# A change to a kernel

A Trainium2 kernel in Tile for eight cores. Each change is traced through the code before it is run; then its result is given, and at the end why.

## The inputs

From the reference program:

~~~python
kernel_name = 'mk_sandwich_d2_jaxref_r8_5852d9'
~~~

The reference program's inputs, by name, type and shape, before any split over the cores:

~~~text
L0_attn_x: bfloat16 [4, 512, 256]
L0_attn_Wq: bfloat16 [256, 2048]
L0_attn_Wk: bfloat16 [256, 2048]
L0_attn_Wv: bfloat16 [256, 2048]
L0_attn_Wo: bfloat16 [2048, 256]
L0_attn_betas: bfloat16 [1, 16, 1, 128]
L0_ffn_router_w: bfloat16 [8, 256]
L0_ffn_w_gate_up: bfloat16 [8, 256, 1024]
L0_ffn_w_down: bfloat16 [8, 512, 256]
L0_ffn_shared_gate_up: bfloat16 [256, 1024]
L0_ffn_shared_down: bfloat16 [512, 256]
L1_attn_Wq: bfloat16 [256, 256]
L1_attn_Wk: bfloat16 [256, 256]
L1_attn_Wv: bfloat16 [256, 256]
L1_attn_Wo: bfloat16 [256, 256]
L1_ffn_weight: bfloat16 [256, 256]
L1_ffn_scale_weight: bfloat16 [256]
L1_ffn_bias: bfloat16 [256]
~~~

## The kernel

This version passes the check below. Parts that the changes do not touch are left out, as marked.

~~~python
import contextlib
import ml_dtypes
import numpy as np
import concourse.bass as bass
import concourse.tile as tile
from concourse import mybir
F32 = mybir.dt.float32
BF16 = mybir.dt.bfloat16
F16 = mybir.dt.float16
ALU = mybir.AluOpType
ACTF = mybir.ActivationFunctionType
AX = mybir.AxisListType
PSUM = bass.MemoryType.PSUM
NH = 8
EPS = 1e-5
# ... lines 16 to 18 left out
    ab = ("core_a", "core_b")
    return {
        "L0_attn_x": (ab, None, None),
        "L0_attn_Wq": (None, "hbm"),
        "L0_attn_Wk": (None, "hbm"),
        "L0_attn_Wv": (None, "hbm"),
        "L0_attn_betas": (None, "hbm", None, None),
    }
def _consts():
    ident = np.eye(128, dtype=np.float32)
    p = np.arange(128)
    t = np.arange(64)
    mask = np.where(t[None, :] <= (p % 64)[:, None], 0.0, NEG).astype(np.float32)
    mask8 = np.tile(mask, (1, 8))
    ind = np.zeros((128, 4, 8), np.float32)
    for tt in range(4):
        for j in range(8):
            ind[:, tt, j] = ((tt * 128 + p) // 64 < j)
    cb = np.concatenate([ident, mask8, ind.reshape(128, 32)], axis=1).astype(ml_dtypes.bfloat16)
    tri = (p[:, None] < p[None, :]).astype(np.float32)
    base = np.tile(np.arange(512, dtype=np.float32)[None, :], (128, 1))
    ch = np.concatenate([ident, base, tri, np.ones((128, 128))], axis=1).astype(np.float16)
    return cb, ch
def kernel(tc: tile.TileContext, ins: dict, outs: list) -> None:
    nc = tc.nc
    out = outs[0]
    v, s, g, pe = nc.vector, nc.scalar, nc.gpsimd, nc.tensor
    cb_np, ch_np = _consts()
    cbd = nc.inline_tensor(cb_np)
    chd = nc.inline_tensor(ch_np)
    with tc.sbuf_pool(name="persist", bufs=1) as P, tc.sbuf_pool(name="small", bufs=4) as S, contextlib.ExitStack() as LATE, contextlib.ExitStack() as ATT:
        A = ATT.enter_context(tc.sbuf_pool(name="attn", bufs=1))
        W = ATT.enter_context(tc.sbuf_pool(name="work", bufs=2))
        x_sb = A.tile([128, 4, 256], BF16, name="x_sb")
        xsrc = ins["L0_attn_x"][0].rearrange("(t p) d -> p t d", p=128)
        nc.sync.dma_start(out=x_sb[:, 0:2, :], in_=xsrc[:, 0:2, :])
        nc.scalar.dma_start(out=x_sb[:, 2:4, :], in_=xsrc[:, 2:4, :])
        ch = P.tile([128, 128 + 512 + 256], F16, name="ch")
        nc.sync.dma_start(out=ch[:], in_=chd[:, :])
        cb = P.tile([128, 128 + 512 + 32], BF16, name="cb")
        ident16 = ch[:, 0:128]
        iota512 = ch[:, 128:640]
        tri16 = ch[:, 640:768]
        ones16 = ch[:, 768:896]
        identb = cb[:, 0:128]
        maskb = cb[:, 128:640]
        indb = cb[:, 640:672].rearrange("p (t j) -> p t j", t=4)
        def ldw(n, shape, src, pool=None, tag=None, bufs=None):
            kw = dict(tag=tag, bufs=bufs) if tag else {}
            w = (pool or P).tile(shape, BF16, name=n, **kw)
            nc.sync.dma_start(out=w[:], in_=src)
            return w
        pk2 = lambda a: a.rearrange("(p k) n -> p k n", k=2)
        big = dict(tag="w4k", bufs=7)
        wk = ldw("wk", [128, 2, 1024], pk2(ins["L0_attn_Wk"]), **big)
        nc.sync.dma_start(out=cb[:], in_=cbd[:, :])
        wq = ldw("wq", [128, 2, 1024], pk2(ins["L0_attn_Wq"]), **big)
        beta_bc = A.tile([128, 1024], BF16, name="beta_bc")
        bsrc = ins["L0_attn_betas"].rearrange("a h b d -> (a b) (h d)")
        nc.sync.dma_start(out=beta_bc[:], in_=bsrc.broadcast_to([128, 1024]))
        wv = ldw("wv", [128, 2, 1024], pk2(ins["L0_attn_Wv"]), **big)
        half = nc.sync.snap(nc.sync.partition_id() % 2)
        xres = P.tile([128, 2, 256], BF16, name="xres")
        xr = ins["L0_attn_x"][0].rearrange("(t j h r) d -> h t j r d", t=2, j=4, h=2, r=32)
        for t in range(2):
            nc.sync.dma_start(out=xres[:, t, :], in_=xr[bass.ds(half, 1), t].rearrange("a j r d -> (a j) r d"))
        wo = ldw("wo", [128, 16, 256], ins["L0_attn_Wo"].rearrange("(s p) n -> p s n", p=128))
        rw = ldw("rw", [8, 256], ins["L0_ffn_router_w"][:, :])
        sgu = ldw("sgu", [128, 2, 1024], pk2(ins["L0_ffn_shared_gate_up"]))
        sdn = ldw("sdn", [128, 4, 256], ins["L0_ffn_shared_down"].rearrange("(p c) n -> p c n", c=4))
        wgu, wdn = [], []
        def ldgu(e, pool=None, **kw):
            wgu.append(ldw(f"wgu{e}", [128, 2, 1024], pk2(ins["L0_ffn_w_gate_up"][e]), pool, **kw))
        def lddn(e, pool=None):
            wdn.append(ldw(f"wdn{e}", [128, 4, 256], ins["L0_ffn_w_down"][e].rearrange("(p c) n -> p c n", c=4), pool))
        l1w = []
        for i, n in enumerate(("L1_attn_Wk", "L1_attn_Wv", "L1_attn_Wq", "L1_attn_Wo", "L1_ffn_weight")):
            l1w.append(ldw(f"l1w{i}", [128, 2, 256], ins[n].rearrange("(k p) n -> p k n", p=128)))
        scw = P.tile([128, 2], BF16, name="scw")
        nc.sync.dma_start(out=scw[:], in_=ins["L1_ffn_scale_weight"].rearrange("(k p) -> p k", p=128), allow_slow_non_contiguous=True)
# ... lines 99 to 117 stand in the diff
            v.reciprocal(r[:], sd[:])
            return mv, r
# ... lines 120 to 127 stand in the diff
                c2 = S.tile([128, 1], F32, tag=f"cs{t}", name="cs")
                g.tensor_tensor(c2[:], csum[t][:], c[:], ALU.add)
                c = c2
            csum[t] = c
            if last:
                o = S.tile([128, 256], F32, tag="olast", name="olast")
                v.tensor_scalar(o[:], op, r[:], c[:], ALU.mult, ALU.subtract)
                v.tensor_tensor(xout, o[:], xin, ALU.add)
            else:
                v.scalar_tensor_tensor(xout, op, r[:], xin, ALU.mult, ALU.add)
        xnT = P.tile([128, 2, 512], F16, name="xnT")
        attT = P.tile([128, 8, NH, 64], BF16, name="attT")
        x1 = P.tile([128, 2, 256], F32, name="x1")
        xn2 = P.tile([128, 2, 256], F16, name="xn2")
        xn2T = P.tile([128, 2, 256], F16, name="xn2T")
        l1T = [P.tile([128, 2, 256], BF16, name=f"l1T{i}") for i in range(5)]
        rwT = P.tile([128, 2, 8], BF16, name="rwT")
        pgs = [P.tile([128, 512], F16, name=f"pg{t}") for t in range(2)]
        p1s = [P.tile([128, 512], F16, name=f"p1{t}") for t in range(2)]
        ohs = [P.tile([128, 8], F16, name=f"oh{t}") for t in range(2)]
        with (
# ... lines 149 to 160 stand in the diff
            s.activation(dummy[:], r[:], ACTF.Exp)
            qT = A.tile([128, NH, 512], BF16, name="qT")
            kT = A.tile([128, NH, 512], BF16, name="kT")
# ... lines 164 to 207 stand in the diff
                    for h in range(NH):
                        c0 = t * 64 + h * 8
                        pe.matmul(dp[:, c0 : c0 + 8], src[:, t, h, :], zb[:, h, :], start=True, stop=True, skip_group_check=True)
# ... lines 211 to 247 stand in the diff
                    nA[j] = A.tile([128, NH, 128], BF16, tag="nA", bufs=3, name="nA")
                for gg in range(2):
                    tiles = {j: PP.tile([128, 4, 128], F32, tag="pp", name="aps") for j in js}
                    for hh in range(4):
                        h = gg * 4 + hh
                        for j in js:
                            q0 = (j % 2) * 64
# ... lines 255 to 290 stand in the diff
                    for a in range(2):
                        c0 = t * 128 + a * 64
                        pe.matmul(sc[a * 64 : a * 64 + 64, h, :], qT[:, h, c0 : c0 + 64], kT[:, h, c0 : c0 + 64], start=False, stop=(h == NH - 1), skip_group_check=True)
                mx = S.tile([128, NH], F32, tag="mx", name="mx")
                v.tensor_reduce(mx[:], sc[:], AX.X, ALU.max)
                d = W.tile([128, NH, 64], F32, tag="d", bufs=1, name="d")
# ... lines 297 to 310 stand in the diff
                        pe.transpose(tp[q0 : q0 + 64, h, :], pn[q0 : q0 + 64, h, :], ident16[q0 : q0 + 64, q0 : q0 + 64])
                v.tensor_copy(pT[:, t], tp[:])
            def qnorm(t):
                for c in range(2):
                    bp = PP.tile([128, 4, 128], F32, tag="pp", name="bp")
# ... lines 316 to 347 stand in the diff
                v.tensor_copy(lg[:], lp[:])
                m8 = S.tile([128, 8], F32, tag="m8", name="m8")
                v.max(m8[:], lg[:])
                idx = S.tile([128, 8], mybir.dt.uint32, tag="idx", name="idx")
                v.max_index(idx[:], m8[:], lg[:])
                idf = S.tile([128, 1], F32, tag="idf", name="idf")
                v.tensor_copy(idf[:], idx[:, 0:1])
                oh = ohs[t]
                v.tensor_scalar(oh[:], iota512[:, 0:8], idf[:], None, ALU.is_equal)
                gt = S.tile([128, 1], F32, tag="gt", name="gt")
# ... lines 358 to 364 stand in the diff
                junk = S.tile([128, 8], F32, tag="junk", name="junk")
                rank = S.tile([128, 1], F32, tag="rank", name="rank")
                v.scalar_tensor_tensor(junk[:], rp[:], 1.0, oh[:], ALU.mult, ALU.mult, accum_out=rank[:])
                slot = S.tile([128, 1], F32, tag="slot", name="slot")
                v.scalar_tensor_tensor(slot[:], idf[:], 64.0, rank[:], ALU.mult, ALU.add)
# ... lines 370 to 421 stand in the diff
        xsT = P.tile([128, 2, 512], F16, name="xsT")
        sT = P.tile([128, 4, 2, 128], F16, name="sT")
        with (
            tc.tile_pool(name="p3", bufs=2, space=PSUM, reuse_waits="tile") as P3,
            tc.tile_pool(name="p3s", bufs=1, space=PSUM, reuse_waits="tile") as P3S,
        ):
            facc = [P3S.tile([128, 256], F32, name=f"facc{t}") for t in range(2)]
            for t in range(2):
                gp = P3.tile([128, 4, 128], F32, tag="gp", name="gps")
                up = P3.tile([128, 4, 128], F32, tag="up", name="ups")
                for c in range(4):
                    for ps, c0 in ((gp, 0), (up, 512)):
                        for k in range(2):
                            pe.matmul(ps[:, c, :], sgu[:, k, c0 + c : c0 + 512 : 4], xn2T[:, k, t * 128 : (t + 1) * 128], start=(k == 0), stop=(k == 1), skip_group_check=True)
                sg = W.tile([128, 512], BF16, tag="sg", name="sg")
                s.activation(sg[:], gp[:].rearrange("p c n -> p (c n)"), ACTF.Silu)
                hT = W.tile([128, 4, 128], BF16, tag="hT", name="hT")
                v.tensor_tensor(hT[:].rearrange("p c n -> p (c n)"), up[:].rearrange("p c n -> p (c n)"), sg[:], ALU.mult)
                for c in range(4):
                    pe.matmul(facc[t][:], hT[:, c, :], sdn[:, c, :], start=(c == 0), stop=False, skip_group_check=True)
            for k in range(2):
                xp = P3.tile([128, 512], F32, tag=("gp", "up")[k], name="xp")
                for t in range(2):
                    pe.matmul(xp[:], xn2[:, t, k::2], pgs[t][:], start=(t == 0), stop=(t == 1))
                (v.tensor_copy if k else s.copy)(xsT[:, k, :], xp[:])
            tp = P3S.tile([128, 4, 2, 128], F16, tag="tph", name="sTp")
            for i in range(4):
                for t in range(2):
                    pe.transpose(tp[:, i, t, :], p1s[t][:, i * 128 : (i + 1) * 128], ident16)
            v.tensor_copy(sT[:], tp[:])
            for i in range(4):
                gp = P3.tile([128, 512], F32, tag="gp", name="gp")
                up = P3.tile([128, 512], F32, tag="up", name="up")
                for ps, c in ((gp, 0), (up, 512)):
                    for k in range(2):
                        for a in range(2):
                            e = 2 * i + a
                            pe.matmul(ps[a * 64 : a * 64 + 64, :], xsT[:, k, e * 64 : e * 64 + 64], wgu[e][:, k, c : c + 512], start=(k == 0), stop=(k == 1), skip_group_check=True)
                sg = W.tile([128, 512], BF16, tag="sg", name="sg")
                s.activation(sg[:], gp[:], ACTF.Silu)
                hh = W.tile([128, 512], BF16, tag="hh", name="hh")
                v.tensor_tensor(hh[:], up[:], sg[:], ALU.mult)
                tp = P3S.tile([128, 4, 128], BF16, tag="tph", name="tph")
                for c in range(4):
                    pe.transpose(tp[:, c, :], hh[:, c::4], identb)
                hT = W.tile([128, 4, 128], BF16, tag="hT", name="hT")
                v.tensor_copy(hT[:], tp[:])
                op = P3S.tile([128, 256], F32, tag="oe", name="oe")
                for c in range(4):
                    for a in range(2):
                        pe.matmul(op[a * 64 : a * 64 + 64, :], hT[:, c, a * 64 : a * 64 + 64], wdn[2 * i + a][:, c, :], start=(c == 0), stop=(c == 3), skip_group_check=True)
                oe = W.tile([128, 256], BF16, tag="oeb", name="oeb")
                s.copy(oe[:], op[:])
                for t in range(2):
                    pe.matmul(facc[t][:], sT[:, i, t, :], oe[:], start=False, stop=(i == 3), skip_group_check=True)
            s.activation(dummy[:], sg[:, 0:1], ACTF.Sqrt, bias=epst[:], scale=0.0)
            for t in range(2):
                post_ln(facc[t][:], x1[:, t, :], x2[:, t, :], t)
        wkT, wvT, wqT, woT, wfT = l1T
        with tc.tile_pool(name="p4", bufs=1, space=PSUM, reuse_waits="tile") as P4:
            xn3 = W.tile([128, 2, 256], F16, name="xn3")
            xn3T = W.tile([128, 2, 256], F16, name="xn3T")
            def ln_T(src, dst, dstT):
                for t in range(2):
                    mv, r = stats([src[:, t, :]])
                    normalize(dst[:, t, :], src[:, t, :], mv, r, 0)
                    tp = P4.tile([128, 2, 128], F16, tag="tp", name="tp4")
                    for k in range(2):
                        pe.transpose(tp[:, k, :], dst[:, t, k * 128 : (k + 1) * 128], ident16)
                    v.tensor_copy(dstT[:, :, t * 128 : (t + 1) * 128], tp[:])
            ln_T(x2, xn3, xn3T)
            pr = []
            for i, w in enumerate((wkT, wvT, wqT)):
                ps = P4.tile([128, 2, 256], F32, name=f"l1p{i}")
                for m in range(2):
                    for k in range(2):
                        pe.matmul(ps[:, m, :], w[:, k, m * 128 : (m + 1) * 128], xn3T[:, k, :], start=(k == 0), stop=(k == 1), skip_group_check=True)
                pr.append(ps)
            ks = W.tile([128, 2, 256], F32, name="ks")
            kv = W.tile([128, 2, 256], F32, name="kv")
            ones = W.tile([128, 256], F32, name="ones")
            g.memset(ones[:], 1.0)
            cum = W.tile([128, 2, 256], F32, name="cum")
            for m in range(2):
                s.copy(ks[:, m, :], pr[0][:, m, :])
                v.tensor_tensor(kv[:, m, :], ks[:, m, :], pr[1][:, m, :], ALU.mult)
                v.tensor_tensor_scan(cum[:, m, :], ones[:], kv[:, m, :], 0.0, ALU.mult, ALU.add)
            mine = W.tile([128, 2, 8], F32, name="mine")
            v.tensor_copy(mine[:], cum[:].rearrange("p m (j r) -> p m j r", r=32)[:, :, :, 31])
            every = W.tile([128, 8, 16], F32, name="every")
            with tc.collective(replica_groups=[list(range(8))], shared_outs=[every[:]], sems=1) as cc:
                (recv,) = cc.sems
                inc = cc.remote_dma_broadcast_einops(every[:], mine[:].rearrange("p m j -> p (m j)"), remote_sem=recv, repeat="R p f -> S p R f")
# ... lines 515 to 518 left out
            off = W.tile([128, 2, 9], F32, name="off")
            g.memset(off[:], 0.0)
            v.tensor_copy(off[:, :, 1:9], every[:, bass.ds(peer, 1), :].rearrange("p a (m j) -> p (a m) j", m=2))
            tot = W.tile([128, 2, 256], F32, name="tot")
            for m in range(2):
                v.tensor_tensor(
                    tot[:, m, :].rearrange("p (j r) -> p j r", r=32),
                    cum[:, m, :].rearrange("p (j r) -> p j r", r=32),
                    off[:, m, bass.ds(vh, 8)].unsqueeze(2).broadcast_to([128, 8, 32]),
                    ALU.add,
                )
            vhat = W.tile([128, 2, 256], BF16, name="vhat")
            v.scalar_tensor_tensor(vhat[:], tot[:], 1.0 / 32, pr[2][:], ALU.mult, ALU.mult)
            for t in range(2):
# ... lines 533 to 535 left out
                post_ln(op[:], x2[:, t, :], x3[:, t, :], t)
            xn4 = W.tile([128, 2, 256], F16, name="xn4")
            xn4T = W.tile([128, 2, 256], F16, name="xn4T")
            ln_T(x3, xn4, xn4T)
            onesb = W.tile([1, 128], BF16, name="onesb")
            g.memset(onesb[:], 1.0)
            yalls = []
            for t in range(2):
# ... lines 544 to 547 left out
                y = W.tile([128, 256], BF16, name=f"y{t}")
                post_ln(op[:], x3[:, t, :], y[:], t, last=True)
                yalls.append(y)
            yall = [W.tile([128, 8, 256], BF16, name=f"yall{t}", bufs=1) for t in range(2)]
            orr = out.rearrange("b (t j h r) d -> t h b j r d", t=2, j=4, h=2, r=32)
            with tc.collective(replica_groups=[list(range(8))], shared_outs=[yall[0][:], yall[1][:]], sems=2) as cc:
                incs = [cc.remote_dma_broadcast_einops(yall[t][:], yalls[t][:], remote_sem=cc.sems[t], repeat="R p f -> S p R f") for t in range(2)]
# ... lines 555 to 559 left out
~~~

## The check

Each version is built for the chip and then run in the instruction-level simulator with its race detector on. The run must end, and the outputs must be finite and agree with the reference within bounds. A version can fail by a data race, a semaphore race, a deadlock, NaN or inf, wrong values, a read of memory that it has not written, or a refusal by the build. The simulator fills memory that was never written with NaN and refuses most reads of bytes that still belong to an earlier tile. Tile gives a tile its slot at its first write; tiles of one tag take their slots in the order in which the code first writes them, while other ready work may be reordered; a deadlock over slots is found when the kernel is built.

## Change 1, to the kernel above

~~~diff
--- before.py
+++ after.py
@@ -99,19 +99,27 @@
         bias1 = ldw("bias1", [1, 256], ins["L1_ffn_bias"].rearrange("(a n) -> a n", a=1))
         for e in range(4):
             ldgu(e, **big)
-            lddn(e)
+            if e < 3:
+                lddn(e)
         for e in range(4, 7):
             ldgu(e, **big)
         epst = P.tile([128, 1], F32, name="epst")
         v.memset(epst[:], EPS)
+        mhalf = P.tile([128, 1], F32, name="mhalf")
+        v.memset(mhalf[:], -0.5)
         dummy = P.tile([128, 1], F32, name="dummy")
-        def stats(srcs):
+        def stats(srcs, pool=False):
             n = len(srcs)
             mv = S.tile([128, n, 2], F32, tag="mv", name="mv")
             for i, a in enumerate(srcs):
                 st = S.tile([128, 6], F32, tag="st", name="st")
                 v.bn_stats(st[:], a)
                 v.bn_aggr(mv[:, i, :], st[:])
+            if pool:
+                r = S.tile([128, n], F32, tag="rs", name="rs")
+                g.tensor_scalar(r[:], mv[:, :, 1], 1.0, EPS, ALU.mult, ALU.add)
+                g.tensor_tensor(r[:], r[:], mhalf[:], ALU.pow)
+                return mv, r
             sd = S.tile([128, n], F32, tag="sd", name="sd")
             s.activation(sd[:], mv[:, :, 1], ACTF.Sqrt, bias=epst[:])
             r = S.tile([128, n], F32, tag="rs", name="rs")
@@ -120,8 +128,8 @@
         def normalize(dst, src, mv, r, i):
             v.tensor_scalar(dst, src, mv[:, i, 0:1], r[:, i : i + 1], ALU.subtract, ALU.mult)
         csum = [None, None]
-        def post_ln(op, xin, xout, t, last=False):
-            mv, r = stats([op])
+        def post_ln(op, xin, xout, t, last=False, pool=False):
+            mv, r = stats([op], pool)
             c = S.tile([128, 1], F32, tag=f"cs{t}", name="cs")
             g.tensor_tensor(c[:], mv[:, 0, 0:1], r[:], ALU.mult)
             if csum[t] is not None:
@@ -149,12 +157,14 @@
             tc.tile_pool(name="pp", bufs=4, space=PSUM) as PP,
             tc.tile_pool(name="pm", bufs=1, space=PSUM) as PM,
         ):
+            scf = P.tile([128, 2], F32, name="scf")
+            g.tensor_copy(scf[:], scw[:])
             s.activation(dummy[:], epst[:], ACTF.Sqrt)
             for t in range(4):
                 mv, r = stats([x_sb[:, t, :]])
                 xn = W.tile([128, 256], F16, tag="xn", bufs=2, name="xn")
                 normalize(xn[:], x_sb[:, t, :], mv, r, 0)
-                tp = PM.tile([128, 2, 128], F16, tag="tp", name="tp")
+                tp = PM.tile([128, 2, 128], F16, tag="tp", bufs=2, name="tp")
                 for k in range(2):
                     pe.transpose(tp[:, k, :], xn[:, k::2], ident16)
                 s.copy(xnT[:, :, t * 128 : (t + 1) * 128], tp[:])
@@ -164,44 +174,62 @@
             sk = A.tile([128, 4, NH, 128], BF16, name="sk")
             sqT = A.tile([128, 4, NH, 128], BF16, name="sqT")
             skT = A.tile([128, 4, NH, 128], BF16, name="skT")
+            vb = A.tile([128, 4, 1024], BF16, name="vb")
+            vd = A.tile([128, 4, 1024], BF16, name="vd")
             zb = A.tile([128, NH, 8], BF16, name="zb")
+            pT = A.tile([128, 4, NH, 64], F16, name="pT")
+            rk = A.tile([128, 4, NH], F32, name="rk")
+            nrk = A.tile([128, 4, NH], F32, name="nrk")
+            rqb = A.tile([128, 4, NH], BF16, name="rqb")
+            rq = A.tile([128, 4, NH], F32, name="rq")
+            obetab = A.tile([128, 1024], BF16, name="obetab")
+            betab = beta_bc
+            memp = [PM.tile([128, 4, 128], F32, name=f"memp{i}") for i in range(2)]
+            mems, nsk, nA = [None] * 8, [None] * 4, [None] * 8
             t4 = lambda a: a.rearrange("p (t n) -> p t n", t=4)
-            for h in range(NH):
+            def kproj(h):
                 ps = PP.tile([128, 512], F32, tag="pp", name="pk")
                 for k in range(2):
                     pe.matmul(ps[:], wk[:, k, h * 128 : (h + 1) * 128], xnT[:, k, :], start=(k == 0), stop=(k == 1))
                 e = W.tile([128, 512], BF16, tag="e", name="e")
                 s.activation(e[:], ps[:], ACTF.Exp)
+                e1 = W.tile([128, 512], BF16, tag="e1", name="e1")
                 if h % 4 == 3:
                     v.tensor_scalar(kT[:, h, :], ps[:], 1.0, None, ALU.add)
                 else:
                     s.activation(kT[:, h, :], ps[:], ACTF.Identity, bias=1.0)
-                e1 = W.tile([128, 512], BF16, tag="e1", name="e1")
                 v.tensor_scalar(e1[:], e[:], 1.0, None, ALU.min)
                 v.tensor_tensor(skT[:, :, h, :], t4(e1[:]), t4(kT[:, h, :]), ALU.max)
-                tp = PM.tile([128, 4, 128], BF16, tag="tp", name="tpk")
+            def ktrans(h):
+                tp = PM.tile([128, 4, 128], BF16, tag="tp", bufs=2, name="tpk")
                 for t in range(4):
                     pe.transpose(tp[:, t, :], skT[:, t, h, :], identb)
                 v.tensor_copy(sk[:, :, h, :], tp[:])
+            qe = [None] * NH
             def qproj(h):
                 ps = PP.tile([128, 512], F32, tag="pp", name="pq")
                 for k in range(2):
                     pe.matmul(ps[:], wq[:, k, h * 128 : (h + 1) * 128], xnT[:, k, :], start=(k == 0), stop=(k == 1))
-                s.copy(qT[:, h, :], ps[:])
                 e = W.tile([128, 512], BF16, tag="e", name="eq")
                 s.activation(e[:], ps[:], ACTF.Exp)
+                if h % 2:
+                    s.copy(qT[:, h, :], ps[:])
+                else:
+                    v.tensor_copy(qT[:, h, :], ps[:])
                 q1 = W.tile([128, 512], BF16, tag="q1", name="q1")
                 g.tensor_scalar(q1[:], qT[:, h, :], 1.0, 1.0, ALU.mult, ALU.add)
+                qe[h] = (e, q1)
+            def qsig(h):
+                e, q1 = qe[h]
                 e1 = W.tile([128, 512], BF16, tag="e1", name="eq1")
                 v.tensor_scalar(e1[:], e[:], 1.0, None, ALU.min)
                 v.tensor_tensor(sqT[:, :, h, :], t4(q1[:]), t4(e1[:]), ALU.max)
-            qproj(0)
-            zp = PP.tile([128, NH, 8], F32, tag="pp", name="zp")
-            for h in range(NH):
-                for t in range(4):
-                    pe.matmul(zp[:, h, :], sk[:, t, h, :], indb[:, t, :], start=(t == 0), stop=(t == 3), skip_group_check=True)
-            v.tensor_scalar(zb[:], zp[:], 1.0 / 128, None, ALU.add)
-            qproj(1)
+            def zsums():
+                zp = PP.tile([128, NH, 8], F32, tag="pp", name="zp")
+                for h in range(NH):
+                    for t in range(4):
+                        pe.matmul(zp[:, h, :], sk[:, t, h, :], indb[:, t, :], start=(t == 0), stop=(t == 3), skip_group_check=True)
+                v.tensor_scalar(zb[:], zp[:], 1.0 / 128, None, ALU.add)
             def denominators(src, dst):
                 dp = PP.tile([128, 512], F32, tag="pp", name="dp")
                 for t in range(4):
@@ -211,37 +239,19 @@
                 for a in range(2):
                     w = dp[a * 64 : a * 64 + 64, a : a + 264].rearrange("p (t x) -> p t x", x=66)[:, :, 0:64]
                     v.reciprocal(dst[a * 64 : a * 64 + 64, :, :], w.rearrange("p t (h j) -> p t h j", j=8)[:, :, :, 0])
-            rk = A.tile([128, 4, NH], F32, name="rk")
-            denominators(skT, rk)
-            nrk = A.tile([128, 4, NH], F32, name="nrk")
-            v.tensor_scalar(nrk[:], rk[:], -1.0, None, ALU.mult)
-            nsk = [None] * 4
-            def mk_nsk(t):
+            def mk_nsk(t, eng):
                 nsk[t] = A.tile([128, NH, 128], BF16, tag="nsk", bufs=2, name="nsk")
-                (v if t == 1 else g).tensor_tensor(nsk[t][:], sk[:, t], nrk[:, t].unsqueeze(2).broadcast_to([128, NH, 128]), ALU.mult)
-            mk_nsk(0)
-            betab = beta_bc
-            obetab = A.tile([128, 1024], BF16, name="obetab")
-            s.activation(betab[:], beta_bc[:], ACTF.Tanh, scale=0.5)
-            g.tensor_scalar(obetab[:], betab[:], -0.5, 0.5, ALU.mult, ALU.add)
-            g.tensor_scalar(betab[:], betab[:], 0.5, 0.5, ALU.mult, ALU.add)
-            mk_nsk(1)
-            qproj(2)
-            qproj(3)
-            vb, vd = [None] * 4, [None] * 4
-            def vproj(t):
-                vb[t] = A.tile([128, 1024], BF16, tag="vb", bufs=3, name="vb")
-                vd[t] = A.tile([128, 1024], BF16, tag="vd", bufs=3, name="vd")
-                for c in range(2):
-                    cs = slice(c * 512, (c + 1) * 512)
-                    ps = PP.tile([128, 512], F32, tag="pp", name="pv")
-                    for k in range(2):
-                        pe.matmul(ps[:], xnT[:, k, t * 128 : (t + 1) * 128], wv[:, k, cs], start=(k == 0), stop=(k == 1))
-                    vv = W.tile([128, 512], BF16, tag="vv", bufs=3, name="vv")
-                    s.copy(vv[:], ps[:])
-                    v.tensor_tensor(vb[t][:, cs], vv[:], betab[:, cs], ALU.mult)
-                    g.tensor_tensor(vd[t][:, cs], vv[:], obetab[:, cs], ALU.mult)
-            nA = [None] * 8
+                eng.tensor_tensor(nsk[t][:], sk[:, t], nrk[:, t].unsqueeze(2).broadcast_to([128, NH, 128]), ALU.mult)
+            vvs = {}
+            def vproj(t, c):
+                cs = slice(c * 512, (c + 1) * 512)
+                ps = PP.tile([128, 512], F32, tag="pp", name="pv")
+                for k in range(2):
+                    pe.matmul(ps[:], xnT[:, k, t * 128 : (t + 1) * 128], wv[:, k, cs], start=(k == 0), stop=(k == 1))
+                vv = W.tile([128, 512], BF16, tag="vv", bufs=3, name="vv")
+                s.copy(vv[:], ps[:])
+                v.tensor_tensor(vb[:, t, cs], vv[:], betab[:, cs], ALU.mult)
+                g.tensor_tensor(vd[:, t, cs], vv[:], obetab[:, cs], ALU.mult)
             def mk_nA(t):
                 js = [j for j in (2 * t, 2 * t + 1) if 1 <= j <= 6]
                 for j in js:
@@ -255,36 +265,19 @@
                             pe.matmul(tiles[j][:, hh, :], sk[q0 : q0 + 64, t, h, :], nsk[t][q0 : q0 + 64, h, :], start=True, stop=True, skip_group_check=True)
                     for j in js:
                         s.copy(nA[j][:, gg * 4 : gg * 4 + 4, :], tiles[j][:])
-            memp = [PM.tile([128, 4, 128], F32, name=f"memp{i}") for i in range(2)]
-            mems = [None] * 8
-            def chain(j):
+            def chain_b(j):
                 t, q0 = j // 2, (j % 2) * 64
                 for h in range(NH):
-                    pe.matmul(memp[h // 4][:, h % 4, :], sk[q0 : q0 + 64, t, h, :], vb[t][q0 : q0 + 64, h * 128 : (h + 1) * 128], start=(j == 0 and h % 4 == 0), stop=False, skip_group_check=True)
+                    pe.matmul(memp[h // 4][:, h % 4, :], sk[q0 : q0 + 64, t, h, :], vb[q0 : q0 + 64, t, h * 128 : (h + 1) * 128], start=(j == 0 and h % 4 == 0), stop=False, skip_group_check=True)
+            def chain_a(j):
                 if j > 0:
                     for h in range(NH):
                         pe.matmul(memp[h // 4][:, h % 4, :], nA[j][:, h, :], mems[j][:, h, :], start=False, stop=False, skip_group_check=True)
                 mems[j + 1] = A.tile([128, NH, 128], BF16, tag="mem", bufs=4, name="mem")
                 s.copy(mems[j + 1][:, 0:4, :], memp[0][:])
                 v.tensor_copy(mems[j + 1][:, 4:8, :], memp[1][:])
-            vproj(0)
-            mk_nA(0)
-            qproj(4)
-            chain(0)
-            qproj(5)
-            vproj(1)
-            mk_nsk(2)
-            mk_nA(1)
-            qproj(6)
-            chain(1)
-            qproj(7)
-            rqb = A.tile([128, 4, NH], BF16, name="rqb")
-            rq = A.tile([128, 4, NH], F32, name="rq")
-            denominators(sqT, rq)
-            v.tensor_copy(rqb[:], rq[:])
-            pT = A.tile([128, 4, NH, 64], F16, name="pT")
-            rsl = []
-            def softmax(t):
+            sms = [None] * 4
+            def soft_a(t):
                 sc = PP.tile([128, NH, 64], F32, tag="pp", name="sc")
                 pe.matmul(sc[:].rearrange("p h n -> p (h n)"), identb, maskb, start=True, stop=False, skip_group_check=True)
                 for h in range(NH):
@@ -297,14 +290,19 @@
                 v.tensor_tensor(d[:], sc[:], mx[:].unsqueeze(2).broadcast_to([128, NH, 64]), ALU.subtract)
                 ex = W.tile([128, NH, 64], F32, tag="ex", bufs=1, name="ex")
                 s.activation(ex[:], d[:], ACTF.Exp, scale=QSCALE)
+                sms[t] = ex
+            def soft_b(t):
+                ex = sms[t]
                 sm = S.tile([128, NH], F32, tag="sm", name="sm")
                 v.tensor_reduce(sm[:], ex[:], AX.X, ALU.add)
                 rs = S.tile([128, NH], F32, tag="rsm", name="rsm")
                 v.reciprocal(rs[:], sm[:])
-                rsl[:] = [rs[:, 0:1]]
                 pn = W.tile([128, NH, 64], F16, tag="pn", name="pn")
                 g.tensor_tensor(pn[:], ex[:], rs[:].unsqueeze(2).broadcast_to([128, NH, 64]), ALU.mult)
-                tp = PM.tile([128, NH, 64], F16, tag="tp", name="tpp")
+                sms[t] = pn
+            def soft_c(t):
+                pn = sms[t]
+                tp = PM.tile([128, NH, 64], F16, tag="tp", bufs=2, name="tpp")
                 for h in range(NH):
                     for a in range(2):
                         q0 = a * 64
@@ -316,32 +314,34 @@
                     for i in range(4):
                         pe.matmul(bp[:, i, :], rqb[:, t, 4 * c + i : 4 * c + i + 1].broadcast_to([128, 128]), identb, start=True, stop=True, skip_group_check=True)
                     v.tensor_tensor(sqT[:, t, 4 * c : 4 * c + 4, :], sqT[:, t, 4 * c : 4 * c + 4, :], bp[:], ALU.mult)
-            def att(j):
+            aps = [None] * 8
+            def att_d(j):
                 t, q0 = j // 2, (j % 2) * 64
-                ap_ = PP.tile([128, NH, 64], F32, tag="pp", name="attp")
+                aps[j] = PP.tile([128, NH, 64], F32, tag="pp", name="attp")
                 for h in range(NH):
-                    pe.matmul(ap_[:, h, :], vd[t][q0 : q0 + 64, h * 128 : (h + 1) * 128], pT[q0 : q0 + 64, t, h, :], start=(h == 0), stop=(j == 0), skip_group_check=True)
+                    pe.matmul(aps[j][:, h, :], vd[q0 : q0 + 64, t, h * 128 : (h + 1) * 128], pT[q0 : q0 + 64, t, h, :], start=(h == 0), stop=(j == 0), skip_group_check=True)
+            def att_m(j):
+                t, q0 = j // 2, (j % 2) * 64
                 if j > 0:
                     for h in range(NH):
-                        pe.matmul(ap_[:, h, :], mems[j][:, h, :], sqT[:, t, h, q0 : q0 + 64], start=False, stop=True, skip_group_check=True)
-                s.copy(attT[:, j], ap_[:])
-            tp = PM.tile([128, 2, 8], BF16, tag="tp", name="tpr")
-            for k in range(2):
-                pe.transpose(tp[:, k, :], rw[:, k::2], identb[0:8, 0:8])
-            v.tensor_copy(rwT[:], tp[:])
-            def wo_ln(t):
-                op = PM.tile([128, 256], F32, tag="o", name="op")
+                        pe.matmul(aps[j][:, h, :], mems[j][:, h, :], sqT[:, t, h, q0 : q0 + 64], start=False, stop=True, skip_group_check=True)
+                s.copy(attT[:, j], aps[j][:])
+            def wo_mm(t):
+                op = PM.tile([128, 256], F32, tag="tp", bufs=2, name="op")
                 for sp in range(16):
                     pe.matmul(op[:], attT[:, t * 4 : t * 4 + 4, :, sp::16], wo[:, sp, :], start=(sp == 0), stop=(sp == 15))
-                post_ln(op[:], xres[:, t, :], x1[:, t, :], t)
-                mv, r = stats([x1[:, t, :]])
+                return op
+            def wo_ln(t, op, pool):
+                post_ln(op[:], xres[:, t, :], x1[:, t, :], t, pool=pool)
+                mv, r = stats([x1[:, t, :]], pool=pool)
                 normalize(xn2[:, t, :], x1[:, t, :], mv, r, 0)
-                tp = PM.tile([128, 2, 128], F16, tag="tp", name="tpx")
+                tp = PM.tile([128, 2, 128], F16, tag="tp", bufs=2, name="tpx")
                 for k in range(2):
                     pe.transpose(tp[:, k, :], xn2[:, t, k::2], ident16)
                 v.tensor_copy(xn2T[:, :, t * 128 : (t + 1) * 128], tp[:])
+                return r
             def router(t):
-                lp = PM.tile([128, 8], F32, tag="o", name="lp")
+                lp = PM.tile([128, 8], F32, tag="tp", bufs=2, name="lp")
                 for k in range(2):
                     pe.matmul(lp[:], xn2T[:, k, t * 128 : (t + 1) * 128], rwT[:, k, :], start=(k == 0), stop=(k == 1))
                 lg = S.tile([128, 8], F32, tag="lg", name="lg")
@@ -358,7 +358,7 @@
                 s.activation(gt[:], m8[:, 0:1], ACTF.Tanh, scale=0.5)
                 g2 = S.tile([128, 1], F32, tag="g2", name="g2")
                 g.tensor_scalar(g2[:], gt[:], 0.5, 0.5, ALU.mult, ALU.add)
-                rp = PM.tile([128, 8], F32, tag="o", name="rp")
+                rp = PM.tile([128, 8], F32, tag="tp", bufs=2, name="rp")
                 pe.matmul(rp[:], tri16, oh[:], start=True, stop=(t == 0))
                 if t == 1:
                     pe.matmul(rp[:], ones16, ohs[0][:], start=False, stop=True)
@@ -370,52 +370,102 @@
                 valid = S.tile([128, 1], F32, tag="valid", name="valid")
                 v.tensor_scalar(valid[:], rank[:], 64.0, None, ALU.is_lt)
                 v.tensor_scalar(p1s[t][:], iota512, slot[:], valid[:], ALU.is_equal, ALU.mult)
-                g.tensor_scalar(pgs[t][:], p1s[t][:], g2[:], 0.0, ALU.mult, ALU.add)
-            softmax(0)
-            qnorm(0)
-            att(0)
-            att(1)
-            vproj(2)
-            mk_nsk(3)
-            mk_nA(2)
-            softmax(1)
-            chain(2)
-            qnorm(1)
-            chain(3)
-            att(2)
-            att(3)
-            vproj(3)
-            mk_nA(3)
-            softmax(2)
-            chain(4)
-            softmax(3)
-            wo_ln(0)
-            qnorm(2)
-            chain(5)
-            att(4)
-            qnorm(3)
-            chain(6)
-            router(0)
-            att(5)
-            att(6)
-            att(7)
-            scf = S.tile([128, 2], F32, name="scf")
-            g.tensor_copy(scf[:], scw[:])
-            for k in range(2):
-                g.tensor_scalar(l1w[4][:, k, :], l1w[4][:, k, :], scf[:, k : k + 1], 0.0, ALU.mult, ALU.add)
-            wo_ln(1)
-            for i in range(5):
-                tp = PP.tile([128, 2, 256], BF16, tag="pp", name="tpw")
-                for k in range(2):
-                    for kk in range(2):
-                        pe.transpose(tp[:, kk, k * 128 : (k + 1) * 128], l1w[i][:, k, kk * 128 : (kk + 1) * 128], identb)
-                s.copy(l1T[i][:], tp[:])
-            router(1)
+                (v if t else g).tensor_scalar(pgs[t][:], p1s[t][:], g2[:], 0.0, ALU.mult, ALU.add)
+            with tc.manual_schedule():
+                kproj(0)
+                kproj(1)
+                for h in range(NH):
+                    if h + 2 < NH:
+                        kproj(h + 2)
+                    else:
+                        qproj(h + 2 - NH)
+                    ktrans(h)
+                s.activation(betab[:], beta_bc[:], ACTF.Tanh, scale=0.5)
+                g.tensor_scalar(obetab[:], betab[:], -0.5, 0.5, ALU.mult, ALU.add)
+                g.tensor_scalar(betab[:], betab[:], 0.5, 0.5, ALU.mult, ALU.add)
+                qproj(2)
+                zsums()
+                qsig(0)
+                qproj(3)
+                qsig(1)
+                denominators(skT, rk)
+                v.tensor_scalar(nrk[:], rk[:], -1.0, None, ALU.mult)
+                mk_nsk(0, g)
+                qproj(4)
+                qsig(2)
+                qsig(3)
+                vproj(0, 0)
+                mk_nsk(1, v)
+                qproj(5)
+                qsig(4)
+                vproj(0, 1)
+                qproj(6)
+                qsig(5)
+                chain_b(0)
+                mk_nA(0)
+                chain_a(0)
+                qproj(7)
+                qsig(6)
+                vproj(1, 0)
+                qsig(7)
+                soft_a(0)
+                denominators(sqT, rq)
+                v.tensor_copy(rqb[:], rq[:])
+                vproj(1, 1)
+                chain_b(1)
+                chain_a(1)
+                soft_b(0)
+                tp = PM.tile([128, 2, 8], BF16, tag="tp", bufs=2, name="tpr")
+                for k in range(2):
+                    pe.transpose(tp[:, k, :], rw[:, k::2], identb[0:8, 0:8])
+                v.tensor_copy(rwT[:], tp[:])
+                for t in range(4):
+                    if t < 3:
+                        mk_nA(t + 1)
+                        soft_a(t + 1)
+                    if t > 0:
+                        chain_b(2 * t)
+                        chain_a(2 * t)
+                    if t < 2:
+                        vproj(t + 2, 0)
+                    soft_c(t)
+                    if t < 2:
+                        vproj(t + 2, 1)
+                        mk_nsk(t + 2, g)
+                    qnorm(t)
+                    if 0 < t < 3:
+                        chain_b(2 * t + 1)
+                    att_d(2 * t)
+                    att_d(2 * t + 1)
+                    if 0 < t < 3:
+                        chain_a(2 * t + 1)
+                    att_m(2 * t)
+                    att_m(2 * t + 1)
+                    if t < 3:
+                        soft_b(t + 1)
+                    if t == 1:
+                        op0 = wo_mm(0)
+                    if t == 2:
+                        wo_ln(0, op0, True)
+                        router(0)
+                        for k in range(2):
+                            g.tensor_scalar(l1w[4][:, k, :], l1w[4][:, k, :], scf[:, k : k + 1], 0.0, ALU.mult, ALU.add)
+                        s.activation(dummy[:], sms[3][:, 0, 0:1], ACTF.Sqrt)
+                op1 = wo_mm(1)
+                r1 = wo_ln(1, op1, False)
+                s.activation(dummy[:], r1[:], ACTF.Silu)
+                for i in range(5):
+                    tp = PP.tile([128, 2, 256], BF16, tag="pp", name="tpw")
+                    for k in range(2):
+                        for kk in range(2):
+                            pe.transpose(tp[:, kk, k * 128 : (k + 1) * 128], l1w[i][:, k, kk * 128 : (kk + 1) * 128], identb)
+                    s.copy(l1T[i][:], tp[:])
+                router(1)
         ATT.close()
         P = LATE.enter_context(tc.sbuf_pool(name="late", bufs=1, reuse_waits="tile"))
         W = LATE.enter_context(tc.sbuf_pool(name="lwork", bufs=2, reuse_waits="tile"))
         ldgu(7, P)
-        for e in range(4, 8):
+        for e in range(3, 8):
             lddn(e, P)
         x2 = P.tile([128, 2, 256], F32, name="x2")
         x3 = P.tile([128, 2, 256], F32, name="x3")
~~~

### Trace

1. Hunks in order.
   - Loads: `wdn[3]` moves out of `persist`. `mhalf` is added, and `stats` gains a Pool path using `ALU.pow`.
   - `post_ln` gains `pool`.
   - `scf` moves to `persist`. Tag `tp` gets `bufs=2`.
   - `vb`/`vd` become whole [128,4,1024] tiles. `kproj`, `ktrans`, `qproj`, `qsig`, `zsums`, `vproj(t, c)`, `chain_b`/`chain_a`, `soft_a/b/c`, `att_d/att_m` and `wo_mm/wo_ln` are split out.
   - Tag `o` folds into `tp`.
   - `pgs[1]` moves to VectorE.
   - All calls go into `with tc.manual_schedule():`. The late pool loads `wdn` 3 to 7.

2. PSUM banks. `pp` has 4, `tp` has 2, and `memp0` and `memp1` have 1 each: 8 of 8. The largest `tp` tile is [128,4,128] BF16 or [128,256] F32, 1 KiB. Each tile fits one bank, and the removed tag `o` pays for the second `tp`.

3. SBUF. `vb`+`vd` go from 12 KiB to 16 KiB, `wdn[3]` returns 2 KiB, and the new scalars are padded columns. Adding the printed tiles gives about 83 KB for persist, 87 KB for attn, 16 KB for work and about 7 KB for small, near 193 KB. The Trainium skill gives about 208 KiB usable, so space closes with more than 5 KiB over.

4. Are the weights indexed correctly? `lddn` appends 0,1,2 and then `for e in range(3, 8)` appends 3..7 before `wdn[2 * i + a]` is used. Index and expert agree.

5. Pool `stats`. `g.tensor_scalar(r[:], mv[:, :, 1], 1.0, EPS, ...)` reads SBUF `mv`, not PSUM; `bn_stats` on VectorE reads the PSUM `op`. Then `r` to the power `mhalf`, with both [128,1] and `mhalf` memset to -0.5, gives (var+eps)^-0.5, the old value. GpSimd touches no PSUM. The Trainium skill does not say which engines take `pow`.

6. `scf[:]` is written from `scw`, whose DMA is issued before the slot-waiting `wgu4`..`wgu6`. It is read in the t=2 trip. Written before read.

7. The `e` and `q1` tags have two slots, yet `qproj(2)` is written before `qsig(0)`. Does it hang? Live tiles are e(0) and e(1); the `Exp` of q2 on ScalarE needs e(0) released by `qsig(0)` on VectorE. Ahead of it on VectorE are `tensor_copy(qT[2])`, needing only PE, and `zb`, needing PE and earlier `sk` copies. `qsig(0)` itself needs e(0) and q1(0), both earlier on their engines. GpSimd's q1(2) also waits for `qsig(0)`, which does not wait for it. No cycle.
   - `qproj(3)`: `Exp` waits for `qsig(1)`, which needs e(1) and q1(1). Clear.
   - `qproj(4)`: `Exp` waits for `qsig(2)`; VectorE first copies qT[4] from PSUM, needing PE only. Clear.
   - `qproj(5)` on: `qsig(3)` is already ahead. Clear.

   The builder must let one engine wait while others go on; the printed lines do not show how `manual_schedule` is implemented.

8. The `nA` tag has three slots. `mk_nA(0)` makes nA[1] and `mk_nA(1)` makes nA[2],nA[3]. At t=1, `mk_nA(2)` makes nA[4] in the slot freed by `chain_a(1)`, and nA[5] needs nA[2], freed only by `chain_a(2)` later in the text.
   - ScalarE stops at the nA[5] copy of gg=0.
   - PE fills two gg=0 banks and two gg=1 banks, four in all. The score tile of `soft_a(2)` takes the bank freed by the nA[4] copy, already done.
   - `chain_b(2)` and `chain_a(2)` need `vb` and mems[2], produced earlier. PE finishes `chain_a(2)`, nA[2] is released, and ScalarE resumes.

   Per-engine order gives no cycle. A slot rule demanding whole text order would refuse it, and nothing printed states such a rule. At t=2 only nA[6] is made; nA[3] was freed at t=1.

9. `nsk`, two slots: nsk[2] comes after `mk_nA(1)` while nsk[0] was last read in `mk_nA(0)`; nsk[3] follows `mk_nA(2)` and reuses nsk[1], read in `mk_nA(1)`. Clear.

10. `mem`, four slots. mems[5] (t=2) takes mems[1], last read by `att_m(1)` at t=0. mems[6] takes mems[2], read by `att_m(2)` at t=1. mems[7] takes mems[3], read by `att_m(3)` at t=1. Every release precedes.

11. Chain arithmetic. Trips: `chain_b(0)/a(0)` and `b(1)/a(1)` before the loop, 2 and 3 at t=1, 4 and 5 at t=2, 6 at t=3. `chain_b(2t+1)` adds to `memp` early. Does it pollute mems[2t+1]? The copies in `chain_a(2t)` are ahead in the text and read `memp`, so the write must follow them. mems[2t+2] is copied after both parts. At j=0 `start=(j == 0 and h % 4 == 0)` clears each bank once, and later columns find clear bits. Values agree. Between chain_b(0) on rows 0-63 and chain_b(1) on rows 64-127 the copies intervene; later pairs have a full-row `chain_a` and copies between.

12. Attention. `att_d(2t)` and `att_d(2t+1)` hold two `pp` banks until `att_m`. Between them only `memp`, `mem` and `nA` are used. `att_d` starts at h=0, which clears the bank's bits; `att_m` adds with start False. For j=0 only the copy remains. `att_m(6)` reads mems[6] and `att_m(7)` mems[7], both made.

13. Tag `tp`: `op0` lives from t=1 to `wo_ln` at t=2. Meanwhile `soft_c(2)` takes the slot of `soft_c(1)`. `tpx` comes after `normalize`, itself after the last `op0` read. No cycle. `op1`, `lp` and `rp` follow in line.

14. Softmax: `ex` has one slot. `soft_b(t)` reads it before `soft_a(t+1)` writes it each trip. `sms[3]` is `pn` when the dummy `Sqrt` reads it, written by `soft_b(3)` just before; values are non-negative. `soft_a(0)` follows `qproj(7)`, so all `qT` exist. `denominators(sqT, rq)` follows `qsig(7)`, `rqb` precedes `qnorm(0)`.

15. `wo_mm(0)` reads attT 0..3 after `att_m(3)`, and `wo_mm(1)` reads 4..7 after `att_m(7)`. Scaled `l1w[4]` precedes its transposes. `wgu4` to `wgu6` wait on sync for `wk`, `wq`, `wv`; nothing inside the manual block needs those three loads.

16. Weighing. Values, spaces and operands close. The riskiest new access is the write of nA[5], closed by `chain_a(2)` on PE, which waits for nothing behind it on ScalarE; `qproj(2)` is next, closed by `qsig(0)`. The remaining danger is a build-time slot deadlock if the manual order is enforced across engines. The forecast is a pass, with deadlock the likeliest alternative.

Verdict before the run: it passes the check (chance of passing: 64 in 100).

### Result

The version deadlocked.

~~~text
concourse.bass_interp.DeadlockException: Deadlock detected!
Tile eq_418 (needed by I-419, InstActivation from kernel.py::214) is waiting for a slot of tag 'e' of pool 'work' (bufs=2); all of that tag's slots are held by eq_387, eq_401.
Tile wgu5_166 (needed by I-167, InstDMACopy from kernel.py::69) is waiting for a slot of tag 'w4k' of pool 'persist' (bufs=7); all of that tag's slots are held by wgu0_150, wgu1_154, wgu2_158, wgu3_162, wgu4_164, wq_117, wv_121.
If the tiles on a line above must be live at the same time, raise bufs= for their tag or give some of them another tag.
Core 0, ins I-169, InstDMACopy from kernel.py::69 deadlocked waiting for instruction I-167, InstDMACopy from kernel.py::69 to start in instruction I-169
Core 0, ins I-420, InstTensorCopy from kernel.py::218 deadlocked waiting for instruction I-419, InstActivation from kernel.py::214 to complete in instruction I-420
Core 0, ins I-422, InstTensorScalarPtr from kernel.py::220 deadlocked waiting for instruction I-420, InstTensorCopy from kernel.py::218 to complete in instruction I-422
Core 0, ins I-456, InstTensorScalarPtr from kernel.py::232 deadlocked waiting for instruction I-420, InstTensorCopy from kernel.py::218 to start in instruction I-456
Core 0, ins I-458, InstTensorScalarPtr from kernel.py::225 deadlocked waiting for instruction I-456, InstTensorScalarPtr from kernel.py::232 to start in instruction I-458
Core 0, ins I-459, InstTensorTensor from kernel.py::226 deadlocked waiting for instruction I-458, InstTensorScalarPtr from kernel.py::225 to complete in instruction I-459
Core 0, ins I-464, InstActivation from kernel.py::214 deadlocked waiting for instruction I-419, InstActivation from kernel.py::214 to start in instruction I-464
Core 0, ins I-465, InstTensorCopy from kernel.py::216 deadlocked waiting for instruction I-464, InstActivation from kernel.py::214 to start in instruction I-465
[cut]
~~~

## Trying a fix

Both slots of tag `e` are held by eq_387 and eq_401, the tiles of `qproj(0)` and `qproj(1)`. I-419, the `Exp` of `qproj(2)` at line 214, needs a third. I-420, the VectorE copy of `qT` at line 218, waits for I-419 to complete: both read one PSUM bank, and Tile serializes two engines there. On VectorE, I-456 (`zb`, line 232) waits behind I-420, and I-458 (`qsig(0)`, line 225), which would release eq_387, waits behind I-456. The cycle closes. The change set it off with `Exp` first, an even-head VectorE copy and `qproj(2)` before `qsig(0)`. The wgu5_166 line follows, since `wq` is still in use. The list is cut. `qproj(4)` before `qsig(2)` repeats this. Three `e` slots cure both and keep the new order.

~~~diff
--- before.py
+++ after.py
@@ -192,5 +192,5 @@
                 for k in range(2):
                     pe.matmul(ps[:], wk[:, k, h * 128 : (h + 1) * 128], xnT[:, k, :], start=(k == 0), stop=(k == 1))
-                e = W.tile([128, 512], BF16, tag="e", name="e")
+                e = W.tile([128, 512], BF16, tag="e", bufs=3, name="e")
                 s.activation(e[:], ps[:], ACTF.Exp)
                 e1 = W.tile([128, 512], BF16, tag="e1", name="e1")
@@ -211,5 +211,5 @@
                 for k in range(2):
                     pe.matmul(ps[:], wq[:, k, h * 128 : (h + 1) * 128], xnT[:, k, :], start=(k == 0), stop=(k == 1))
-                e = W.tile([128, 512], BF16, tag="e", name="eq")
+                e = W.tile([128, 512], BF16, tag="e", bufs=3, name="eq")
                 s.activation(e[:], ps[:], ACTF.Exp)
                 if h % 2:
~~~

`qproj(2)` and `qproj(4)` find at most two live `e` tiles, so each `Exp` starts and the VectorE copy can follow. The third `q1` waits on GpSimd alone, and `qsig(0)` does not need it. The slot costs 1 KiB, raising about 193 KB to 194 KB of about 208 KiB. Hidden faults remain possible: nA[5] waiting for `chain_a(2)`, or `ALU.pow` on GpSimd. The nA[5] order closes when recounted, so a pass is likelier. Chance of passing: 77 in 100.

The patched version passed the check.

The run confirms that a third `e` slot alone removes the deadlock, with `q1` still at two, and that no other fault stops the check; the patched version was not run on a chip. Both lines add a slot rather than order, so the patch cures the fault, keeps the whole change and gives up 1 KiB per partition. Writing the even-head copy ahead of `Exp` in `qproj` is another place to mend; no run tried it. The space totals were not measured.

## Why change 1 failed

Tile orders accesses by two engines to one PSUM bank, two reads included, so a reader inherits the slot wait of the reader written before it. The Trainium skill's page "PSUM — Partial Sum Buffer" counts reads against reads as collisions. Before the change `s.copy(qT[:, h, :], ps[:])` stood on ScalarE ahead of `Exp`, and each `qproj` held its own VectorE reader of `e`.

On a chip. The build stops while the instructions are being ordered, so no program exists and nothing reaches a chip.

The trace in hindsight. Step 7 visited the spot and closed it with "`tensor_copy(qT[2])`, needing only PE". It assumed that two readers of one PSUM tile are free of each other, though `qproj` prints both reads of `ps`.

The same step repeated the error for `qproj(4)`: with two slots its `Exp` needs `qsig(2)`, written after it, and VectorE copies `qT[4]` first. That is a second ring, not run by itself. With three slots it needs `qsig(1)`, which is earlier. `qproj(3)` was rightly cleared, since its copy is on ScalarE.

Step 16 closed the same place by `qsig(0)`, which is the blocked instruction. The `nA` order of step 8 stands in the patched version too, and it passed.

To carry over. When a change splits a producer from the reader that frees its slot and fixes each engine's order, follow the slot wait into every engine that reads or writes the same PSUM bank, read against read included. Ask whether the freeing instruction stands behind one of those accesses.
